# A change to a kernel

A Trainium2 kernel in raw Bass. Each change is traced through the code before it is run; then its result is given, and at the end why.

## The inputs

From the reference program:

~~~python
kernel_name = 'mk_adj_resnorm_d4_adj_r2_6266d7'
~~~

The reference program's inputs, by name, type and shape:

~~~text
x: float32 [64, 128, 256]
adj: float32 [128, 128]
L0_gnn_w3_w: float32 [256, 512]
L0_gnn_w3_b: float32 [256]
L0_gnn_u3_w: float32 [256, 256]
L0_gnn_u3_b: float32 [256]
L0_gnn_w4_w: float32 [256, 512]
L0_gnn_w4_b: float32 [256]
L0_gnn_w5_w: float32 [256, 512]
L0_gnn_w5_b: float32 [256]
L0_gnn_u5_w: float32 [256, 256]
L0_gnn_u5_b: float32 [256]
L1_gnn_Wq: float32 [256, 256]
L1_gnn_Wk: float32 [256, 256]
L1_gnn_Wv: float32 [256, 256]
L2_gnn_w_qkv: float32 [256, 768]
L2_gnn_w_proj: float32 [256, 256]
L2_gnn_b_proj: float32 [256]
L2_gnn_ln_gamma: float32 [256]
L2_gnn_ln_beta: float32 [256]
L3_gnn_W: float32 [256, 256]
L3_gnn_a: float32 [512, 1]
L3_gnn_beta: float32 [1]
~~~

## The kernel

This version passes the check below. Parts that the changes do not touch are left out, as marked.

~~~python
import concourse.bass as bass
from concourse import mybir
from contextlib import ExitStack
F32 = mybir.dt.float32
F16 = mybir.dt.float16
ALU = mybir.AluOpType
ACT = mybir.ActivationFunctionType
AX = mybir.AxisListType
B, N, D, H = 64, 128, 256, 8
P = 128
GB = 4
NG = B // GB
T = GB * N
KC = D // P
HD = D // H
HC = P // HD
ITERS = 3
EPS = 1e-5
W_SCALE = 16.0
ADJ_SCALE = 64.0
NO_EDGE = -1e30
SLOPE = 0.2
GRU_STEPS = ("spread", "keep", "reset", "gated", "fresh", "update", "candidate", "blend", "state", "nodes")
def gru_steps(more):
    out = []
    for it in range(ITERS):
        for s in GRU_STEPS:
            out.append(("gru", s, it))
            if s == "fresh" and it == 0:
                out.append(("gru", "x_keep", it))
            if s == "candidate" and it == ITERS - 1 and more:
                out.append(("gru", "next_x", it))
    return out
def att_steps():
    t = [("ln", 0), ("ln_out", 0), ("x1T", 0), ("x1T", 1), ("q1T", 0), ("q1T", 1), ("v1", 0), ("v1", 1), ("rel", 0)]
    t += [("out1", b) for b in range(GB)] + [("mix1", 0), ("ln", 1), ("ln_out", 1)]
    t += [("x2T", 0), ("x2T", 1), ("q2T", 0), ("q2T", 1), ("k2T", 0), ("k2T", 1), ("v2", 0), ("v2", 1)]
    t += [("score", 0), ("score", 1), ("score", 2), ("score", 3)]
    for b in range(GB):
        t += [("probT", 2 * b), ("probT", 2 * b + 1), ("head_out", b)]
        if b + 2 < GB:
            t += [("score", 2 * b + 4), ("score", 2 * b + 5)]
    t += [("oT", 0), ("oT", 1), ("proj", 0), ("proj", 1)]
    return [("att",) + s for s in t]
def end_steps():
    t = [("ln", 2), ("ln_out", 2), ("mix2", 0), ("ln", 3), ("ln_out", 3), ("x3T", 0), ("x3T", 1)]
    t += [("h3", b) for b in range(GB)]
    t += [("edge", 0), ("edge_soft", 0), ("attT", 0), ("out3", 0), ("out3", 1), ("elu", 0), ("ln", 4), ("ln_out", 4)]
    return [("end",) + s for s in t]
NO_TILE = ("ln", "ln_out", "mix1", "mix2", "edge_soft", "elu")
ATT_TILES = [s[1:] for s in att_steps() if s[1] not in NO_TILE]
END_TILES = [s[1:] for s in end_steps() if s[1] not in NO_TILE]
def _default():
    n = dict(g=len(gru_steps(True)), a=len(att_steps()), e=len(end_steps()))
    return "".join(c for _, c in sorted([((i + 0.5) / n[c], c) for c in "age" for i in range(n[c])]))
MERGE = {e: _default() for e in ("pe", "act", "dve", "pool")}
def body_order(engine, streams):
    steps = {"g": gru_steps(True), "a": att_steps(), "e": end_steps()}
    out = [steps[c].pop(0) for c in MERGE[engine]]
    assert not any(steps.values())
    return [s for s in out if s[0] in streams]
class Signal:
    def __init__(self, ctx, nc, name, per_group, step=1, base=0):
        self.sem = ctx.enter_context(nc.semaphore(name))
        self.per_group, self.step = per_group, step
        self.base = base
    def setup(self, eng):
        eng.sem_inc(self.sem, self.base)
    def at(self, g, k):
        return (g * self.per_group + k) * self.step + self.base
def build(nc, x, adj, w3_w, w3_b, u3_w, u3_b, w4_w, w4_b, w5_w, w5_b, u5_w, u5_b, Wq, Wk, Wv,
          w_qkv, w_proj, b_proj, ln_gamma, ln_beta, W3l, a3l, beta3l, out):
    ctx = ExitStack()
    with ctx:
        def sb(name, shape, dt=F32):
            return ctx.enter_context(nc.sbuf_tensor(name, shape, dt))
        def hilo(name, shape):
            return sb(name + "_hi", shape, F16), sb(name + "_lo", shape, F16)
        def sig(name, per_group, step=1, base=0):
            return Signal(ctx, nc, name, per_group, step, base)
        ident = sb("ident", [P, P])
# ... lines 82 to 90 left out
        WR, WZR, WH = hilo("WR", [P, KC, D]), hilo("WZR", [P, KC, D]), hilo("WH", [P, KC, D])
        UG, UH = hilo("UG", [P, KC, D]), hilo("UH", [P, KC, D])
        WQK, WV1 = hilo("WQK", [P, KC, D]), hilo("WV1", [P, KC, D])
        WQ2, WK2, WV2 = hilo("WQ2", [P, KC, D]), hilo("WK2", [P, KC, D]), hilo("WV2", [P, KC, D])
# ... lines 95 to 98 left out
        xT = sb("xT", [P, KC, T])
        hTs, hNs = hilo("hTs", [P, KC, T]), hilo("hNs", [P, GB, D])
        aTs, rhs_ = hilo("aTs", [P, KC, T]), hilo("rhTs", [P, KC, T])
        t_reset, t_update = sb("t_reset", [P, KC, T]), sb("t_update", [P, KC, T])
        cand, rh2 = sb("cand", [P, KC, T]), sb("rh2", [P, KC, T])
        diff = sb("diff", [P, KC, T])
        gru_out = rh2[:, :, :].rearrange("p c t -> p (c t)").rearrange("p (b d) -> p b d", b=GB)
        y = sb("y", [P, GB, D])
        y_end = sb("y_end", [P, GB, D])
        xs = [sb("x1", [P, GB, D]), sb("x2", [P, GB, D]), sb("x3", [P, GB, D]), y_end]
        xTs, x3Ts = hilo("xTs", [P, KC, T]), hilo("x3Ts", [P, KC, T])
        q1s = hilo("q1s", [P, KC, T])
        vr = hilo("vr", [P, GB, D + N])
        rm = sb("rm", [P, T])
        u1 = sb("u1", [P, GB, D])
# ... lines 114 to 122 left out
        ex = sb("ex", [P, 4, HC * N])
        pTs = hilo("pTs", [P, 2, H, N])
        o_n = sb("o_n", [P, GB, D])
        oTs = q1s
        proj_o = sb("proj_o", [P, GB, D])
        base2 = sb("base2", [P, GB, D])
        ln_o = sb("ln_o", [P, GB, D])
# ... lines 130 to 142 left out
        def bank(name):
            return ctx.enter_context(nc.psum_tensor(name, [P, 512], F32))
        SA = [bank(f"SA{i}") for i in range(2)]
        SG = [bank(f"SG{i}") for i in range(2)]
        ST = [bank(f"ST{i}") for i in range(2)]
        SE = [bank(f"SE{i}") for i in range(2)]
        w_in, consts = sig("w_in", 0, 16), sig("consts", 0)
        prep, wps, whi, wlo = sig("prep", 0), sig("wps", 0), sig("whi", 0), sig("wlo", 0)
        x_loaded = sig("x_loaded", 1, 16)
# ... lines 152 to 157 left out
        z_ps, z_t, c_ps, c_t = (sig(n, 6) for n in ("z_ps", "z_t", "c_ps", "c_t"))
        d_f, u_f, h_new, hN_ps = (sig(n, 6) for n in ("d_f", "u_f", "h_new", "hN_ps"))
        y0 = sig("y0", 2)
        tile_ps, etile_ps = sig("tile_ps", len(ATT_TILES)), sig("etile_ps", len(END_TILES))
        LN_NAMES = (("ln_stats", GB), ("ln_aggr", GB), ("ln_ve", 1), ("ln_rstd", 1), ("ln_out", GB))
        ln_att = {n: sig("att_" + n, 2 * c) for n, c in LN_NAMES}
        ln_end = {n: sig("end_" + n, 3 * c) for n, c in LN_NAMES}
        def ln_sig(name, k):
            s = (ln_att if k < 2 else ln_end)[name]
            return s, (k if k < 2 else k - 2) * s.per_group // (2 if k < 2 else 3)
        x_hi, x_lo = sig("x_hi", 2 * KC), sig("x_lo", 2 * KC)
        x3_hi, x3_lo = sig("x3_hi", KC), sig("x3_lo", KC)
        q1_hi, q1_lo, v1_hi, v1_lo = (sig(n, 2) for n in ("q1_hi", "q1_lo", "v1_hi", "v1_lo"))
        rm_f, rm_hi, rm_lo = (sig(n, 1) for n in ("rm_f", "rm_hi", "rm_lo"))
# ... lines 172 to 181 left out
        presum_f, edge_f, enmax_f, eex_f, erinv_f = (sig("presum_f", 1), sig("edge_f", 2), sig("enmax_f", 1),
                                                    sig("eex_f", 1), sig("erinv_f", 1))
        a3_hi, a3_lo, g3_f, m3_f, e3_f, p3_f, y3_f = (sig("a3_hi", 1), sig("a3_lo", 1), sig("g3_f", GB, base=GB),
                                                      sig("m3_f", 1), sig("e3_f", 1), sig("p3_f", 1), sig("y3_f", 1))
        relu_f, lng_f = sig("relu_f", 1), sig("lng_f", 1)
        stored = sig("stored", 1, 16, base=16)
        TILE = {name: i for tiles in (ATT_TILES, END_TILES) for i, name in enumerate(tiles)}
        FREED = {}
        for c in range(2):
            FREED["x1T", c], FREED["x2T", c], FREED["x3T", c] = (x_lo, c + 1), (x_lo, c + 3), (x3_lo, c + 1)
            FREED["q1T", c], FREED["v1", c] = (q1_lo, c + 1), (v1_lo, c + 1)
            FREED["q2T", c], FREED["k2T", c], FREED["v2", c] = (q2_lo, c + 1), (k2_lo, c + 1), (v2_lo, c + 1)
            FREED["oT", c], FREED["proj", c], FREED["out3", c] = (oT_lo, c + 1), (proj_f, c + 1), (g3_f, 2 * c + 2)
        for b in range(GB):
            FREED["out1", b], FREED["head_out", b], FREED["h3", b] = (n2_f, b + 1), (o_f, b + 1), (h3_f, b + 1)
        for s in range(2 * GB):
            FREED["score", s], FREED["probT", s] = (sm_f, s + 1), (pT_lo, s + 1)
        FREED["rel", 0], FREED["edge", 0], FREED["attT", 0] = (rm_f, 1), (presum_f, 1), (a3_lo, 1)
        def tile(name, k):
            return (ST if (name, k) in ATT_TILES else SE)[TILE[name, k] % 2]
        def tile_full(eng, g, name, k):
            s = tile_ps if (name, k) in ATT_TILES else etile_ps
            eng.wait_ge(s.sem, s.at(g, TILE[name, k] + 1))
        def wait(eng, s, g, k):
            eng.wait_ge(s.sem, s.at(g, k))
        def first(g):
            return isinstance(g, int) and g == 0
        passed = sig("passed", 0)
        def gate(eng, s, g, k):
            wait(eng, s, g, k)
            eng.sem_inc(passed.sem, 1)
        stage = {}
        def staged(name, home, cols):
            stage[name] = home.rearrange("p a b -> p (a b)")[:, 0:KC * cols].rearrange("p (k d) -> p k d", k=KC)
            return stage[name]
        LOADS = [(staged("w3", t_reset, 2 * D), w3_w), (staged("w4", t_update, 2 * D), w4_w),
                 (staged("w5", cand, 2 * D), w5_w), (staged("u3", rh2, D), u3_w), (staged("u5", diff, D), u5_w),
                 (staged("Wq", y_end, D), Wq), (staged("Wk", xs[0], D), Wk), (staged("Wv", xs[1], D), Wv),
                 (staged("wp", h3f, D), w_proj), (staged("wg", y, D), W3l)]
        qkv_home = ex[:, :, :].rearrange("p a b -> p (a b)")[:, 0:KC * 3 * D].rearrange("p (k d) -> p k d", k=KC)
        a_bc = u1[:, 0:2, :]
# ... lines 223 to 226 left out
        N_LOADS = len(LOADS) + 1 + 1 + 5 + 3 + 1 + 2
        PREPARED = {}
        PREP_COUNT = 13
        WT = [(adjT, "adj", ADJ_SCALE, N), (WR, "wr", W_SCALE, D), (WZR, "wzr", W_SCALE, D), (WH, "wh", W_SCALE, D),
              (UG, "u3", W_SCALE, D), (UH, "u5", W_SCALE / 2, D), (WV1, "Wv", W_SCALE, D), (WQK, "qk", W_SCALE, D)]
        WN = [(WQ2, qkv_home[:, :, 0:D], W_SCALE * HD ** -0.5), (WK2, qkv_home[:, :, D:2 * D], W_SCALE),
# ... lines 233 to 236 left out
        def x_of(g, src):
            return src[bass.ds(g * GB, GB)].rearrange("b n d -> n b d")
        def run_all(eng, name, gru, tail):
            def body(g, streams, more=True):
                for kind, step, k in body_order(name, streams):
                    if kind == "gru" and (more or step != "next_x"):
                        gru(step, k, g + 2)
                    if kind == "att":
                        tail(step, k, g + 1)
                    if kind == "end":
                        tail(step, k, g)
            gru("next_x", 0, -1)
            body(-2, ("gru",))
            body(-1, ("gru", "att"))
            with eng.Fori(0, NG - 3) as g:
                body(g, ("gru", "att", "end"))
            body(NG - 3, ("gru", "att", "end"), more=False)
            body(NG - 2, ("att", "end"))
            body(NG - 1, ("end",))
        @block.sync
        def _(sp):
# ... lines 258 to 266 left out
            with nc.allow_non_contiguous_dma("biases, one element per partition"):
# ... lines 268 to 270 left out
                for dst, src in nc_dma:
                    sp.dma_start(dst, src).then_inc(w_in.sem, 16)
            def load_x(g, first=False):
                if not first:
                    wait(sp, x_kept, g - 1, 1)
                    wait(sp, xT_ps, g - 1, KC)
                    wait(sp, hN_lo, g - 1, 2)
                sp.dma_start(x_in[:, :, :], x_of(g, x)).then_inc(x_loaded.sem, 16)
            def stack(g):
                for j in range(HC):
                    for dst, src, parts, lo_done in ((qst, q2s, (0, 0, 1), q2_lo), (kst, k2s, (0, 1, 0), k2_lo)):
                        if j == 0:
                            wait(sp, lo_done, g, 2)
                        for r, part in enumerate(parts):
                            d = dst[HD * r:HD * (r + 1), :, :].rearrange("p (c j) t -> p c j t", j=HC)[:, :, j, :]
                            sp.dma_start(d, src[part][HD * j:HD * (j + 1), :, :]).then_inc(stacked.sem, 16)
            def store(g):
                wait(sp, ln_end["ln_out"], g, 3 * GB)
                sp.dma_start(x_of(g, out), xs[3][:, :, :]).then_inc(stored.sem, 16)
            stored.setup(sp)
            load_x(0, first=True)
            load_x(1)
            load_x(2)
            stack(0)
            with sp.Fori(0, NG - 3) as g:
                load_x(g + 3)
                stack(g + 1)
                store(g)
            for g in (NG - 3, NG - 2):
                stack(g + 1)
                store(g)
            store(NG - 1)
            wait(sp, stored, NG - 1, 1)
        @block.gpsimd
        def _(pool):
# ... lines 306 to 310 left out
            pool.wait_ge(consts.sem, 3)
            def gru(step, it, g):
                k0 = KC * it
                h = xT if it == 0 else hT
                if step == "next_x":
                    for p in range(2):
                        ps = slice(2 * p, 2 * p + 2)
                        wait(pool, hN_hi, g + 1, p + 1)
                        pool.tensor_tensor(hNs[1][:, ps, :], x_in[:, ps, :], hNs[0][:, ps, :], ALU.subtract)\
                            .then_inc(hN_lo.sem, 1)
                    for c in range(KC):
                        wait(pool, hT_hi, g + 1, c + 1)
                        wait(pool, hT0, g + 1, c + 1)
                        pool.tensor_tensor(hTs[1][:, c, :], xT[:, c, :], hTs[0][:, c, :], ALU.subtract)\
                            .then_inc(hT_lo.sem, 1)
                if step == "gated":
                    for c in range(KC):
                        wait(pool, rh_hi, g, k0 + c + 1)
                        pool.tensor_tensor(rhs_[1][:, c, :], rh2[:, c, :], rhs_[0][:, c, :], ALU.subtract)\
                            .then_inc(rh_lo.sem, 1)
                if step == "candidate":
                    for c in range(KC):
                        wait(pool, c_t, g, k0 + c + 1)
                        pool.tensor_tensor(diff[:, c, :], cand[:, c, :], h[:, c, :], ALU.subtract)\
                            .then_inc(d_f.sem, 1)
                if step == "state" and it + 1 < ITERS:
                    for c in range(KC):
                        wait(pool, hT_hi, g, k0 + KC + c + 1)
                        pool.tensor_tensor(hTs[1][:, c, :], hT[:, c, :], hTs[0][:, c, :], ALU.subtract)\
                            .then_inc(hT_lo.sem, 1)
            def tail(step, k, g):
                if step == "ln":
                    s, n = ln_sig("ln_ve", k)
                    wait(pool, s, g, n + 1)
                    pool.tensor_tensor(rstd[:, k, :], vareps[:, k, :], half[:, 0:GB], ALU.pow)\
                        .then_inc(ln_sig("ln_rstd", k)[0].sem, 1)
                if step == "ln" and k == 2:
                    lb = lnbeta_b[:, :].rearrange("p (a d) -> p a d", a=1).broadcast_to([P, GB, D])
                    pool.tensor_tensor(base2[:, :, :], xs[1][:, :, :], lb, ALU.add).then_inc(base_f.sem, 1)
                    wait(pool, proj_f, g, 2)
                    wait(pool, base_f, g, 1)
                    pool.tensor_tensor(base2[:, :, :], base2[:, :, :], proj_o[:, :, :], ALU.add).then_inc(baseo_f.sem, 1)
                if step == "rel":
                    wait(pool, rm_hi, g, 1)
                    pool.tensor_tensor(vr[1][:, :, D:D + N], rm[:, :].rearrange("p (b n) -> p b n", b=GB),
                                       vr[0][:, :, D:D + N], ALU.subtract).then_inc(rm_lo.sem, 1)
                if step == "mix1":
                    wait(pool, n2_f, g, GB)
                    pool.tensor_tensor(rstd[:, 5, :], norm2[:, :], half[:, 0:GB], ALU.pow).then_inc(rn_f.sem, 1)
                if step == "ln_out" and k == 2:
                    wait(pool, ln_end["ln_out"], g, GB)
                    gb = gamma_b[:, :].rearrange("p (a d) -> p a d", a=1).broadcast_to([P, GB, D])
                    pool.tensor_tensor(ln_g[:, :, :], ln_o[:, :, :], gb, ALU.mult).then_inc(lng_f.sem, 1)
                if step == "edge":
                    wait(pool, h3_hi, g, 1)
                    pool.tensor_tensor(h3s[1][:, :, :], h3f[:, :, 0:D], h3s[0][:, :, :], ALU.subtract)\
                        .then_inc(h3_lo.sem, 1)
                    pool.tensor_scalar(bh[:, :, :], h3f[:, :, 0:D], beta_b[:, 0:1], 0.0, ALU.mult, ALU.add)\
                        .then_inc(bh_f.sem, 1)
                if step == "elu":
                    wait(pool, relu_f, g, 1)
                    pool.tensor_tensor(bh[:, :, :], bh[:, :, :], xs[2][:, :, :], ALU.add).then_inc(p3_f.sem, 1)
            pool.wait_ge(w_in.sem, 16 * N_LOADS)
            pool.wait_ge(wlo.sem, len(WT) + len(WN))
            run_all(pool, "pool", gru, tail)
        @block.tensor
        def _(pe):
            def mm3(dst, lhsT, rhs, first, last, again=False):
                pe.matmul(dst, lhsT[0], rhs[0], start=first, stop=False, skip_group_check=again)
                pe.matmul(dst, lhsT[0], rhs[1], start=False, stop=False, skip_group_check=again)
                return pe.matmul(dst, lhsT[1], rhs[0], start=False, stop=last, skip_group_check=again)
            def pair(t, *idx):
                return t[0][idx], t[1][idx]
            def project(dst, w, c, act, first, last, again=False):
                for k in range(KC):
                    r = mm3(dst, pair(w, slice(None), k, slice(c * P, (c + 1) * P)), pair(act, slice(None), k),
                            first and k == 0, last and k == KC - 1, again)
                return r
# ... lines 389 to 392 left out
            for i, (dst, name, _, cols) in enumerate(WT):
# ... lines 394 to 408 left out
                r.then_inc(wps.sem, 1)
            pe.wait_ge(wlo.sem, len(WT) + len(WN))
            def nodes_to_features(banks, src_n, done):
                for c in range(KC):
                    for b in range(GB):
                        r = pe.transpose(banks[c][:, b * N:(b + 1) * N], src_n[:, b, c * P:(c + 1) * P], ident[:, :])
                    r.then_inc(done.sem, 1)
            def gru(step, it, g):
                k0 = KC * it
                if step == "next_x":
                    wait(pe, x_loaded, g + 1, 1)
                    if not (isinstance(g, int) and g == -1):
                        wait(pe, c_t, g, KC * ITERS)
                    for c in range(KC):
                        for b in range(GB):
                            r = pe.transpose(SA[c][:, b * N:(b + 1) * N], x_in[:, b, c * P:(c + 1) * P], ident[:, :])
                        r.then_inc(xT_ps.sem, 1)
                if step == "spread":
                    if it == 0 and not (isinstance(g, int) and g == 0):
                        wait(pe, y0, g - 1, 2)
                    wait(pe, hN_lo, g, k0 + 2)
                    if it == 0:
                        wait(pe, hT0, g, KC)
                    for c in range(KC):
                        for b in range(GB):
                            r = mm3(SA[c][:, b * N:(b + 1) * N], pair(hNs, slice(None), b, slice(c * P, (c + 1) * P)),
                                    (adjT[0][:, :], adjT[1][:, :]), True, True)
                        r.then_inc(a_ps.sem, 1)
                if step == "keep":
                    wait(pe, hT_lo, g, k0 + 2)
                    for c in range(KC):
                        project(SG[c][:, :], UG, c, hTs, True, False)
                if step == "reset":
                    wait(pe, a_lo, g, k0 + 2)
                    for c in range(KC):
                        project(SG[c][:, :], WR, c, aTs, False, True).then_inc(r_ps.sem, 1)
                if step == "fresh":
                    for c in range(KC):
                        project(SA[c][:, :], WH, c, aTs, True, False)
                if step == "update":
                    for c in range(KC):
                        wait(pe, r_t, g, k0 + c + 1)
                        project(SG[c][:, :], WZR, c, aTs, False, True, again=True).then_inc(z_ps.sem, 1)
                if step == "candidate":
                    wait(pe, rh_lo, g, k0 + 2)
                    for c in range(KC):
                        project(SA[c][:, :], UH, c, rhs_, False, True).then_inc(c_ps.sem, 1)
                if step == "nodes":
                    if it + 1 == ITERS and not (isinstance(g, int) and g == NG - 1):
                        wait(pe, hT0, g + 1, KC)
                    wait(pe, c_t, g, k0 + KC)
                    for c in range(KC):
                        wait(pe, h_new, g, k0 + c + 1)
                        for b in range(GB):
                            r = pe.transpose(SA[b // 2][:, (b % 2) * D + c * P:(b % 2) * D + (c + 1) * P],
                                             hT[:, c, b * N:(b + 1) * N], ident[:, :])
                            if c == KC - 1 and b % 2:
                                r.then_inc(hN_ps.sem, 1)
            def free_bank(name, k, g):
                tiles, i = ATT_TILES if (name, k) in ATT_TILES else END_TILES, TILE[name, k]
                if i >= 2:
                    s, n = FREED[tiles[i - 2]]
                    wait(pe, s, g, n)
                elif tiles is END_TILES or not first(g):
                    s, n = FREED[tiles[max(j for j in range(len(tiles)) if j % 2 == i)]]
                    wait(pe, s, g - 1, n)
            def tail(step, k, g):
                if (step, k) not in TILE:
                    return
                free_bank(step, k, g)
                t = tile(step, k)
                if step in ("x1T", "x2T", "x3T"):
                    layer = int(step[1]) - 1
                    s, n = ln_sig("ln_out", (0, 1, 3)[layer])
                    wait(pe, s, g, n + GB)
                    for b in range(GB):
                        r = pe.transpose(t[:, b * N:(b + 1) * N], xs[layer][:, b, k * P:(k + 1) * P], ident[:, :])
                elif step in ("q1T", "q2T", "k2T"):
                    wait(pe, x_lo, g, 2 if step == "q1T" else 4)
                    r = project(t[:, :], dict(q1T=WQK, q2T=WQ2, k2T=WK2)[step], k, xTs, True, True)
                elif step in ("v1", "v2"):
                    w = WV1 if step == "v1" else WV2
                    for b in range(2):
                        bb = 2 * k + b
                        for kk in range(KC):
                            r = mm3(t[:, b * D:(b + 1) * D], pair(xTs, slice(None), kk, slice(bb * N, (bb + 1) * N)),
                                    pair(w, slice(None), kk), kk == 0, kk == KC - 1)
                elif step == "rel":
                    wait(pe, q1_lo, g, 2)
                    for b in range(GB):
                        cols = slice(b * N, (b + 1) * N)
                        for kk in range(KC):
                            r = mm3(t[:, cols], pair(xTs, slice(None), kk, cols), pair(q1s, slice(None), kk, cols),
                                    kk == 0, kk == KC - 1)
                elif step == "out1":
                    wait(pe, v1_lo, g, 2)
                    wait(pe, rm_lo, g, 1)
                    r = mm3(t[:, 0:D + N], pair(vr, slice(None), k, slice(D, D + N)), pair(vr, slice(None), k), True, True)
                elif step == "score":
                    b, half_ = k // 2, k % 2
# ... lines 509 to 534 left out
                elif step == "h3":
                    wait(pe, x3_lo, g, 2)
                    for kk in range(KC):
                        r = mm3(t[:, 0:D + 2], pair(x3Ts, slice(None), kk, slice(k * N, (k + 1) * N)),
# ... lines 539 to 548 left out
                elif step == "out3":
                    wait(pe, a3_lo, g, 1)
                    wait(pe, h3_lo, g, 1)
                    for b in range(2):
                        bb = 2 * k + b
                        r = mm3(t[:, b * D:(b + 1) * D], pair(aT3, slice(None), bb), pair(h3s, slice(None), bb), True, True)
                r.then_inc((tile_ps if (step, k) in ATT_TILES else etile_ps).sem, 1)
            run_all(pe, "pe", gru, tail)
        @block.scalar
        def _(act):
            def scaled(dst, src_, scale, done):
                act.activation(dst, src_, ACT.Copy, scale=scale).then_inc(done.sem, 1)
            for i, (dst, _, scale, cols) in enumerate(WT):
# ... lines 562 to 568 left out
            for dst, src_, scale in WN:
                scaled(dst[0][:, :, :], src_[:, :, :], scale, whi)
            act.wait_ge(wlo.sem, len(WT) + len(WN))
            def gru(step, it, g):
                k0 = KC * it
                if step == "next_x":
                    if not (isinstance(g, int) and g == -1):
                        wait(act, a_ps, g, KC * ITERS)
                    wait(act, x_loaded, g + 1, 1)
                    for p in range(2):
                        act.activation(hNs[0][:, 2 * p:2 * p + 2, :], x_in[:, 2 * p:2 * p + 2, :], ACT.Copy)\
                            .then_inc(hN_hi.sem, 1)
                    for c in range(KC):
                        wait(act, xT_ps, g + 1, c + 1)
                        act.activation(hTs[0][:, c, :], SA[c][:, :], ACT.Copy).then_inc(hT_hi.sem, 1)
                    for c in range(KC):
                        act.activation(xT[:, c, :], SA[c][:, :], ACT.Copy).then_inc(hT0.sem, 1)
                if step == "x_keep":
                    if not (isinstance(g, int) and g == 0):
                        wait(act, y0, g - 1, 2)
                    act.activation(x_keep[:, :, :], x_in[:, :, :], ACT.Copy).then_inc(x_kept.sem, 1)
                if step == "spread":
                    for c in range(KC):
                        wait(act, a_ps, g, k0 + c + 1)
                        scaled(aTs[0][:, c, :], SA[c][:, :], 1 / ADJ_SCALE, a_hi)
                if step == "reset":
                    for c in range(KC):
                        wait(act, r_ps, g, k0 + c + 1)
                        act.activation(t_reset[:, c, :], SG[c][:, :], ACT.Tanh, bias=gru_bias[:, 0, c:c + 1],
                                       scale=0.5 / W_SCALE).then_inc(r_t.sem, 1)
                if step == "update":
                    for c in range(KC):
                        wait(act, z_ps, g, k0 + c + 1)
                        act.activation(t_update[:, c, :], SG[c][:, :], ACT.Tanh, bias=gru_bias[:, 1, c:c + 1],
                                       scale=0.5 / W_SCALE).then_inc(z_t.sem, 1)
                if step == "candidate":
                    for c in range(KC):
                        wait(act, c_ps, g, k0 + c + 1)
                        act.activation(cand[:, c, :], SA[c][:, :], ACT.Tanh, bias=gru_bias[:, 2, c:c + 1],
                                       scale=1 / W_SCALE).then_inc(c_t.sem, 1)
                if step == "state" and it + 1 < ITERS:
                    for c in range(KC):
                        wait(act, h_new, g, k0 + c + 1)
                        act.activation(hTs[0][:, c, :], hT[:, c, :], ACT.Copy).then_inc(hT_hi.sem, 1)
                if step == "nodes" and it + 1 < ITERS:
                    for p in range(2):
                        wait(act, hN_ps, g, k0 + p + 1)
                        act.activation(hNs[0][:, 2 * p:2 * p + 2, :], SA[p][:, :].rearrange("p (b d) -> p b d", b=2),
                                       ACT.Copy).then_inc(hN_hi.sem, 1)
            def tail(step, k, g):
                if step in ("head_out", "proj", "out3"):
                    return
                if (step, k) in TILE:
                    t = tile(step, k)
                    if step not in ("rel", "score"):
                        tile_full(act, g, step, k)
                pairs = slice(2 * k, 2 * k + 2)
                if step in ("x1T", "x2T"):
                    scaled(xTs[0][:, k, :], t[:, :], 1.0, x_hi)
                elif step == "x3T":
                    scaled(x3Ts[0][:, k, :], t[:, :], 1.0, x3_hi)
                elif step == "q1T":
                    scaled(q1s[0][:, k, :], t[:, :], 1 / W_SCALE, q1_hi)
                elif step == "v1":
                    scaled(vr[0][:, pairs, 0:D], t[:, :].rearrange("p (b d) -> p b d", b=2), 1 / W_SCALE, v1_hi)
                elif step == "rel":
# ... lines 635 to 679 left out
        def _(dve):
            def low(dst, src_, scale, hi, done):
                dve.scalar_tensor_tensor(out=dst, in0=src_, scalar=scale, in1=hi, op0=ALU.mult, op1=ALU.subtract)\
                    .then_inc(done.sem, 1)
# ... lines 684 to 716 left out
            for i, (dst, src_, scale) in enumerate(WN):
                dve.wait_ge(whi.sem, len(WT) + i + 1)
                low(dst[1][:, :, :], src_[:, :, :], scale, dst[0][:, :, :], wlo)
            dve.wait_ge(wlo.sem, len(WT) + len(WN))
            def gru(step, it, g):
                k0 = KC * it
                h = xT if it == 0 else hT
                if step == "spread":
                    for c in range(KC):
                        wait(dve, a_hi, g, k0 + c + 1)
                        low(aTs[1][:, c, :], SA[c][:, :], 1 / ADJ_SCALE, aTs[0][:, c, :], a_lo)
                if step == "gated":
                    if it == 0 and not first(g):
                        wait(dve, ln_att["ln_out"], g - 1, GB)
                    for c in range(KC):
                        wait(dve, r_t, g, k0 + c + 1)
                        dve.scalar_tensor_tensor(out=rh2[:, c, :], in0=t_reset[:, c, :], scalar=1.0, in1=h[:, c, :],
                                                 op0=ALU.add, op1=ALU.mult).then_inc(rh_f.sem, 1)
                        wait(dve, rh_f, g, k0 + c + 1)
                        dve.tensor_copy(rhs_[0][:, c, :], rh2[:, c, :]).then_inc(rh_hi.sem, 1)
                if step == "blend":
                    for c in range(KC):
                        wait(dve, d_f, g, k0 + c + 1)
                        wait(dve, z_t, g, k0 + c + 1)
                        dve.scalar_tensor_tensor(out=diff[:, c, :], in0=t_update[:, c, :], scalar=1.0,
                                                 in1=diff[:, c, :], op0=ALU.add, op1=ALU.mult).then_inc(u_f.sem, 1)
                        wait(dve, u_f, g, k0 + c + 1)
                        dve.scalar_tensor_tensor(out=hT[:, c, :], in0=diff[:, c, :], scalar=0.5, in1=h[:, c, :],
                                                 op0=ALU.mult, op1=ALU.add).then_inc(h_new.sem, 1)
                if step == "nodes":
                    for p in range(2):
                        ps = slice(2 * p, 2 * p + 2)
                        t = SA[p][:, :].rearrange("p (b d) -> p b d", b=2)
                        if it + 1 < ITERS:
                            wait(dve, hN_hi, g, k0 + 2 + p + 1)
                            dve.tensor_tensor(hNs[1][:, ps, :], t, hNs[0][:, ps, :], ALU.subtract)\
                                .then_inc(hN_lo.sem, 1)
                        else:
                            wait(dve, x_kept, g, 1)
                            wait(dve, hN_ps, g, k0 + p + 1)
                            dve.tensor_tensor(gru_out[:, ps, :], t, x_keep[:, ps, :], ALU.add).then_inc(y0.sem, 1)
            norm_of = ((gru_out, xs[0]), (y, xs[1]), (proj_o, ln_o), (y_end, xs[2]), (y_end, xs[3]))
            norm_in = ((y0, 2), (y1_f, GB), (proj_f, 2), (y2_f, 1), (y3_f, 1))
            def tail(step, k, g):
                t = tile(step, k) if (step, k) in TILE else None
                pairs = slice(2 * k, 2 * k + 2)
                if step == "ln":
# ... lines 764 to 771 left out
                    wait(dve, ag, g, n + GB)
                    dve.tensor_scalar(vareps[:, k, :], meanvar[:, k, :, 1], EPS, None, ALU.add)\
                        .then_inc(ln_sig("ln_ve", k)[0].sem, 1)
                elif step == "ln_out":
                    if k == 1 and not first(g):
                        wait(dve, base_f, g - 1, 1)
                    s, n = ln_sig("ln_rstd", k)
                    wait(dve, s, g, n + 1)
                    src_, dst = norm_of[k]
                    for b in range(GB):
                        dve.tensor_scalar(dst[:, b, :], src_[:, b, :], meanvar[:, k, b, 0:1], rstd[:, k, b:b + 1],
                                          ALU.subtract, ALU.mult).then_inc(ln_sig("ln_out", k)[0].sem, 1)
                elif step == "x3T":
                    wait(dve, x3_hi, g, k + 1)
                    low(x3Ts[1][:, k, :], t[:, :], 1.0, x3Ts[0][:, k, :], x3_lo)
                elif step in ("x1T", "x2T"):
                    wait(dve, x_hi, g, 2 * (int(step[1]) - 1) + k + 1)
                    low(xTs[1][:, k, :], t[:, :], 1.0, xTs[0][:, k, :], x_lo)
                elif step == "q1T":
                    wait(dve, q1_hi, g, k + 1)
                    low(q1s[1][:, k, :], t[:, :], 1 / W_SCALE, q1s[0][:, k, :], q1_lo)
                elif step == "v1":
                    wait(dve, v1_hi, g, k + 1)
                    low(vr[1][:, pairs, 0:D], t[:, :].rearrange("p (b d) -> p b d", b=2), 1 / W_SCALE,
# ... lines 796 to 809 left out
                elif step == "mix1":
                    wait(dve, rn_f, g, 1)
                    for b in range(GB):
                        dve.scalar_tensor_tensor(out=y[:, b, :], in0=u1[:, b, :], scalar=rstd[:, 5, b:b + 1],
                                                 in1=xs[0][:, b, :], op0=ALU.mult, op1=ALU.add).then_inc(y1_f.sem, 1)
                elif step == "q2T":
                    wait(dve, q2_hi, g, k + 1)
# ... lines 817 to 852 left out
                elif step == "proj":
                    if not first(g):
                        wait(dve, baseo_f, g - 1, 1)
                        wait(dve, ln_end["ln_out"], g - 1, GB)
                    tile_full(dve, g, step, k)
                    bb = bproj_b[:, :].rearrange("p (a d) -> p a d", a=1).broadcast_to([P, 2, D])
# ... lines 859 to 869 left out
                elif step == "edge_soft":
# ... lines 871 to 873 left out
                    dve.scalar_tensor_tensor(out=edge[:, :], in0=presum[:, :], scalar=SLOPE, in1=presum[:, :],
                                             op0=ALU.mult, op1=ALU.max).then_inc(edge_f.sem, 1)
                    wait(dve, edge_f, g, 1)
                    dve.tensor_tensor(ev, ev, ab, ALU.mult).then_inc(edge_f.sem, 1)
# ... lines 878 to 894 left out
                elif step == "elu":
                    wait(dve, g3_f, g, GB)
                    dve.tensor_scalar(m3[:, :, :], g3[:, :, :], 0.0, None, ALU.min).then_inc(m3_f.sem, 1)
                    wait(dve, p3_f, g, 1)
                    wait(dve, e3_f, g, 1)
                    dve.scalar_tensor_tensor(out=y_end[:, :, :], in0=e3[:, :, :], scalar=-1.0, in1=bh[:, :, :],
                                             op0=ALU.add, op1=ALU.add).then_inc(y3_f.sem, 1)
            run_all(dve, "dve", gru, tail)
_INS = ['x', 'adj', 'L0_gnn_w3_w', 'L0_gnn_w3_b', 'L0_gnn_u3_w', 'L0_gnn_u3_b', 'L0_gnn_w4_w', 'L0_gnn_w4_b',
# ... lines 904 to 906 left out
def kernel(**inputs):
# ... lines 908 to 913 left out
    for name in _INS:
        a = _np.ascontiguousarray(inputs[name])
        arrays[f"in_{name}"] = a
        args.append(nc.dram_tensor(f"in_{name}", a.shape, _mybir.dt.from_np(a.dtype), kind="ExternalInput").ap())
    args.append(nc.dram_tensor("out_x", (B, N, D), F32, kind="ExternalOutput").ap())
# ... lines 919 to 922 left out
~~~

## The check

Each version is built for the chip and then run in the instruction-level simulator with its race detector on. The run must end, and the outputs must be finite and agree with the reference within bounds. A version can fail by a data race, a semaphore race, a deadlock, NaN or inf, wrong values, a read of memory that it has not written, or a refusal by the build. The simulator fills memory that was never written with NaN and refuses most reads of bytes that still belong to an earlier tile.

## Change 1, to the kernel above

~~~diff
--- before.py
+++ after.py
@@ -31,31 +31,35 @@
             if s == "candidate" and it == ITERS - 1 and more:
                 out.append(("gru", "next_x", it))
     return out
-def att_steps():
+def lin_steps():
     t = [("ln", 0), ("ln_out", 0), ("x1T", 0), ("x1T", 1), ("q1T", 0), ("q1T", 1), ("v1", 0), ("v1", 1), ("rel", 0)]
     t += [("out1", b) for b in range(GB)] + [("mix1", 0), ("ln", 1), ("ln_out", 1)]
-    t += [("x2T", 0), ("x2T", 1), ("q2T", 0), ("q2T", 1), ("k2T", 0), ("k2T", 1), ("v2", 0), ("v2", 1)]
+    return [("lin",) + s for s in t]
+def att_steps():
+    t = [("x2T", 0), ("x2T", 1), ("q2T", 0), ("q2T", 1), ("k2T", 0), ("k2T", 1), ("v2", 0), ("v2", 1)]
     t += [("score", 0), ("score", 1), ("score", 2), ("score", 3)]
     for b in range(GB):
         t += [("probT", 2 * b), ("probT", 2 * b + 1), ("head_out", b)]
         if b + 2 < GB:
             t += [("score", 2 * b + 4), ("score", 2 * b + 5)]
-    t += [("oT", 0), ("oT", 1), ("proj", 0), ("proj", 1)]
+    t += [("oT", 0), ("oT", 1), ("proj", 0), ("proj", 1), ("base", 0)]
     return [("att",) + s for s in t]
 def end_steps():
     t = [("ln", 2), ("ln_out", 2), ("mix2", 0), ("ln", 3), ("ln_out", 3), ("x3T", 0), ("x3T", 1)]
     t += [("h3", b) for b in range(GB)]
     t += [("edge", 0), ("edge_soft", 0), ("attT", 0), ("out3", 0), ("out3", 1), ("elu", 0), ("ln", 4), ("ln_out", 4)]
     return [("end",) + s for s in t]
-NO_TILE = ("ln", "ln_out", "mix1", "mix2", "edge_soft", "elu")
+NO_TILE = ("ln", "ln_out", "mix1", "mix2", "edge_soft", "elu", "base")
+LIN_TILES = [s[1:] for s in lin_steps() if s[1] not in NO_TILE]
 ATT_TILES = [s[1:] for s in att_steps() if s[1] not in NO_TILE]
 END_TILES = [s[1:] for s in end_steps() if s[1] not in NO_TILE]
+MERGE = {}
 def _default():
-    n = dict(g=len(gru_steps(True)), a=len(att_steps()), e=len(end_steps()))
-    return "".join(c for _, c in sorted([((i + 0.5) / n[c], c) for c in "age" for i in range(n[c])]))
+    n = dict(g=len(gru_steps(True)), a=len(att_steps()), e=len(end_steps()), l=len(lin_steps()))
+    return "".join(c for _, c in sorted([((i + 0.5) / n[c] + (.1 if c == "l" else 0), c) for c in "eagl" for i in range(n[c])]))
 MERGE = {e: _default() for e in ("pe", "act", "dve", "pool")}
 def body_order(engine, streams):
-    steps = {"g": gru_steps(True), "a": att_steps(), "e": end_steps()}
+    steps = {"g": gru_steps(True), "l": lin_steps(), "a": att_steps(), "e": end_steps()}
     out = [steps[c].pop(0) for c in MERGE[engine]]
     assert not any(steps.values())
     return [s for s in out if s[0] in streams]
@@ -101,12 +105,12 @@
         aTs, rhs_ = hilo("aTs", [P, KC, T]), hilo("rhTs", [P, KC, T])
         t_reset, t_update = sb("t_reset", [P, KC, T]), sb("t_update", [P, KC, T])
         cand, rh2 = sb("cand", [P, KC, T]), sb("rh2", [P, KC, T])
-        diff = sb("diff", [P, KC, T])
+        diff = cand
         gru_out = rh2[:, :, :].rearrange("p c t -> p (c t)").rearrange("p (b d) -> p b d", b=GB)
         y = sb("y", [P, GB, D])
         y_end = sb("y_end", [P, GB, D])
         xs = [sb("x1", [P, GB, D]), sb("x2", [P, GB, D]), sb("x3", [P, GB, D]), y_end]
-        xTs, x3Ts = hilo("xTs", [P, KC, T]), hilo("x3Ts", [P, KC, T])
+        x1Ts, x2Ts, x3Ts = hilo("x1Ts", [P, KC, T]), hilo("x2Ts", [P, KC, T]), hilo("x3Ts", [P, KC, T])
         q1s = hilo("q1s", [P, KC, T])
         vr = hilo("vr", [P, GB, D + N])
         rm = sb("rm", [P, T])
@@ -123,7 +127,7 @@
         ex = sb("ex", [P, 4, HC * N])
         pTs = hilo("pTs", [P, 2, H, N])
         o_n = sb("o_n", [P, GB, D])
-        oTs = q1s
+        oTs = x2Ts
         proj_o = sb("proj_o", [P, GB, D])
         base2 = sb("base2", [P, GB, D])
         ln_o = sb("ln_o", [P, GB, D])
@@ -145,7 +149,7 @@
         SA = [bank(f"SA{i}") for i in range(2)]
         SG = [bank(f"SG{i}") for i in range(2)]
         ST = [bank(f"ST{i}") for i in range(2)]
-        SE = [bank(f"SE{i}") for i in range(2)]
+        SL, SE = [bank("SL")], [bank("SE")]
         w_in, consts = sig("w_in", 0, 16), sig("consts", 0)
         prep, wps, whi, wlo = sig("prep", 0), sig("wps", 0), sig("whi", 0), sig("wlo", 0)
         x_loaded = sig("x_loaded", 1, 16)
@@ -158,14 +162,16 @@
         z_ps, z_t, c_ps, c_t = (sig(n, 6) for n in ("z_ps", "z_t", "c_ps", "c_t"))
         d_f, u_f, h_new, hN_ps = (sig(n, 6) for n in ("d_f", "u_f", "h_new", "hN_ps"))
         y0 = sig("y0", 2)
-        tile_ps, etile_ps = sig("tile_ps", len(ATT_TILES)), sig("etile_ps", len(END_TILES))
+        lin_ps, att_ps, end_ps = (sig("lin_ps", len(LIN_TILES)), sig("att_ps", len(ATT_TILES)),
+                                  sig("end_ps", len(END_TILES)))
         LN_NAMES = (("ln_stats", GB), ("ln_aggr", GB), ("ln_ve", 1), ("ln_rstd", 1), ("ln_out", GB))
-        ln_att = {n: sig("att_" + n, 2 * c) for n, c in LN_NAMES}
+        ln_lin = {n: sig("lin_" + n, 2 * c) for n, c in LN_NAMES}
         ln_end = {n: sig("end_" + n, 3 * c) for n, c in LN_NAMES}
         def ln_sig(name, k):
-            s = (ln_att if k < 2 else ln_end)[name]
+            s = (ln_lin if k < 2 else ln_end)[name]
             return s, (k if k < 2 else k - 2) * s.per_group // (2 if k < 2 else 3)
-        x_hi, x_lo = sig("x_hi", 2 * KC), sig("x_lo", 2 * KC)
+        x1_hi, x1_lo = sig("x1_hi", KC), sig("x1_lo", KC)
+        x2_hi, x2_lo = sig("x2_hi", KC), sig("x2_lo", KC)
         x3_hi, x3_lo = sig("x3_hi", KC), sig("x3_lo", KC)
         q1_hi, q1_lo, v1_hi, v1_lo = (sig(n, 2) for n in ("q1_hi", "q1_lo", "v1_hi", "v1_lo"))
         rm_f, rm_hi, rm_lo = (sig(n, 1) for n in ("rm_f", "rm_hi", "rm_lo"))
@@ -185,10 +191,12 @@
                                                       sig("m3_f", 1), sig("e3_f", 1), sig("p3_f", 1), sig("y3_f", 1))
         relu_f, lng_f = sig("relu_f", 1), sig("lng_f", 1)
         stored = sig("stored", 1, 16, base=16)
-        TILE = {name: i for tiles in (ATT_TILES, END_TILES) for i, name in enumerate(tiles)}
+        TILE = {name: (i, tiles, banks, s) for tiles, banks, s in
+                ((LIN_TILES, SL, lin_ps), (ATT_TILES, ST, att_ps), (END_TILES, SE, end_ps))
+                for i, name in enumerate(tiles)}
         FREED = {}
         for c in range(2):
-            FREED["x1T", c], FREED["x2T", c], FREED["x3T", c] = (x_lo, c + 1), (x_lo, c + 3), (x3_lo, c + 1)
+            FREED["x1T", c], FREED["x2T", c], FREED["x3T", c] = (x1_lo, c + 1), (x2_lo, c + 1), (x3_lo, c + 1)
             FREED["q1T", c], FREED["v1", c] = (q1_lo, c + 1), (v1_lo, c + 1)
             FREED["q2T", c], FREED["k2T", c], FREED["v2", c] = (q2_lo, c + 1), (k2_lo, c + 1), (v2_lo, c + 1)
             FREED["oT", c], FREED["proj", c], FREED["out3", c] = (oT_lo, c + 1), (proj_f, c + 1), (g3_f, 2 * c + 2)
@@ -198,10 +206,11 @@
             FREED["score", s], FREED["probT", s] = (sm_f, s + 1), (pT_lo, s + 1)
         FREED["rel", 0], FREED["edge", 0], FREED["attT", 0] = (rm_f, 1), (presum_f, 1), (a3_lo, 1)
         def tile(name, k):
-            return (ST if (name, k) in ATT_TILES else SE)[TILE[name, k] % 2]
+            i, _, banks, _ = TILE[name, k]
+            return banks[i % len(banks)]
         def tile_full(eng, g, name, k):
-            s = tile_ps if (name, k) in ATT_TILES else etile_ps
-            eng.wait_ge(s.sem, s.at(g, TILE[name, k] + 1))
+            i, _, _, s = TILE[name, k]
+            eng.wait_ge(s.sem, s.at(g, i + 1))
         def wait(eng, s, g, k):
             eng.wait_ge(s.sem, s.at(g, k))
         def first(g):
@@ -215,7 +224,7 @@
             stage[name] = home.rearrange("p a b -> p (a b)")[:, 0:KC * cols].rearrange("p (k d) -> p k d", k=KC)
             return stage[name]
         LOADS = [(staged("w3", t_reset, 2 * D), w3_w), (staged("w4", t_update, 2 * D), w4_w),
-                 (staged("w5", cand, 2 * D), w5_w), (staged("u3", rh2, D), u3_w), (staged("u5", diff, D), u5_w),
+                 (staged("w5", cand, 2 * D), w5_w), (staged("u3", rh2, D), u3_w), (staged("u5", xs[2], D), u5_w),
                  (staged("Wq", y_end, D), Wq), (staged("Wk", xs[0], D), Wk), (staged("Wv", xs[1], D), Wv),
                  (staged("wp", h3f, D), w_proj), (staged("wg", y, D), W3l)]
         qkv_home = ex[:, :, :].rearrange("p a b -> p (a b)")[:, 0:KC * 3 * D].rearrange("p (k d) -> p k d", k=KC)
@@ -239,18 +248,19 @@
         def run_all(eng, name, gru, tail):
             def body(g, streams, more=True):
                 for kind, step, k in body_order(name, streams):
-                    if kind == "gru" and (more or step != "next_x"):
-                        gru(step, k, g + 2)
-                    if kind == "att":
-                        tail(step, k, g + 1)
-                    if kind == "end":
-                        tail(step, k, g)
+                    if kind == "gru":
+                        if more or step != "next_x":
+                            gru(step, k, g + 3)
+                    else:
+                        tail(step, k, g + dict(lin=2, att=1, end=0)[kind])
             gru("next_x", 0, -1)
-            body(-2, ("gru",))
-            body(-1, ("gru", "att"))
-            with eng.Fori(0, NG - 3) as g:
-                body(g, ("gru", "att", "end"))
-            body(NG - 3, ("gru", "att", "end"), more=False)
+            body(-3, ("gru",))
+            body(-2, ("gru", "lin"))
+            body(-1, ("gru", "lin", "att"))
+            with eng.Fori(0, NG - 4) as g:
+                body(g, ("gru", "lin", "att", "end"))
+            body(NG - 4, ("gru", "lin", "att", "end"), more=False)
+            body(NG - 3, ("lin", "att", "end"))
             body(NG - 2, ("att", "end"))
             body(NG - 1, ("end",))
         @block.sync
@@ -291,12 +301,13 @@
             load_x(0, first=True)
             load_x(1)
             load_x(2)
+            load_x(3)
             stack(0)
-            with sp.Fori(0, NG - 3) as g:
-                load_x(g + 3)
+            with sp.Fori(0, NG - 4) as g:
+                load_x(g + 4)
                 stack(g + 1)
                 store(g)
-            for g in (NG - 3, NG - 2):
+            for g in (NG - 4, NG - 3, NG - 2):
                 stack(g + 1)
                 store(g)
             store(NG - 1)
@@ -344,9 +355,13 @@
                     wait(pool, s, g, n + 1)
                     pool.tensor_tensor(rstd[:, k, :], vareps[:, k, :], half[:, 0:GB], ALU.pow)\
                         .then_inc(ln_sig("ln_rstd", k)[0].sem, 1)
-                if step == "ln" and k == 2:
+                if step == "base":
+                    if not first(g):
+                        wait(pool, y3_f, g - 1, 1)
+                    wait(pool, ln_lin["ln_out"], g, 2 * GB)
                     lb = lnbeta_b[:, :].rearrange("p (a d) -> p a d", a=1).broadcast_to([P, GB, D])
                     pool.tensor_tensor(base2[:, :, :], xs[1][:, :, :], lb, ALU.add).then_inc(base_f.sem, 1)
+                if step == "ln" and k == 2:
                     wait(pool, proj_f, g, 2)
                     wait(pool, base_f, g, 1)
                     pool.tensor_tensor(base2[:, :, :], base2[:, :, :], proj_o[:, :, :], ALU.add).then_inc(baseo_f.sem, 1)
@@ -465,12 +480,12 @@
                             if c == KC - 1 and b % 2:
                                 r.then_inc(hN_ps.sem, 1)
             def free_bank(name, k, g):
-                tiles, i = ATT_TILES if (name, k) in ATT_TILES else END_TILES, TILE[name, k]
-                if i >= 2:
-                    s, n = FREED[tiles[i - 2]]
+                i, tiles, banks, _ = TILE[name, k]
+                if i >= len(banks):
+                    s, n = FREED[tiles[i - len(banks)]]
                     wait(pe, s, g, n)
                 elif tiles is END_TILES or not first(g):
-                    s, n = FREED[tiles[max(j for j in range(len(tiles)) if j % 2 == i)]]
+                    s, n = FREED[tiles[max(j for j in range(len(tiles)) if j % len(banks) == i)]]
                     wait(pe, s, g - 1, n)
             def tail(step, k, g):
                 if (step, k) not in TILE:
@@ -484,21 +499,22 @@
                     for b in range(GB):
                         r = pe.transpose(t[:, b * N:(b + 1) * N], xs[layer][:, b, k * P:(k + 1) * P], ident[:, :])
                 elif step in ("q1T", "q2T", "k2T"):
-                    wait(pe, x_lo, g, 2 if step == "q1T" else 4)
-                    r = project(t[:, :], dict(q1T=WQK, q2T=WQ2, k2T=WK2)[step], k, xTs, True, True)
+                    wait(pe, x1_lo if step == "q1T" else x2_lo, g, KC)
+                    r = project(t[:, :], dict(q1T=WQK, q2T=WQ2, k2T=WK2)[step], k,
+                                x1Ts if step == "q1T" else x2Ts, True, True)
                 elif step in ("v1", "v2"):
-                    w = WV1 if step == "v1" else WV2
+                    w, xt = (WV1, x1Ts) if step == "v1" else (WV2, x2Ts)
                     for b in range(2):
                         bb = 2 * k + b
                         for kk in range(KC):
-                            r = mm3(t[:, b * D:(b + 1) * D], pair(xTs, slice(None), kk, slice(bb * N, (bb + 1) * N)),
+                            r = mm3(t[:, b * D:(b + 1) * D], pair(xt, slice(None), kk, slice(bb * N, (bb + 1) * N)),
                                     pair(w, slice(None), kk), kk == 0, kk == KC - 1)
                 elif step == "rel":
                     wait(pe, q1_lo, g, 2)
                     for b in range(GB):
                         cols = slice(b * N, (b + 1) * N)
                         for kk in range(KC):
-                            r = mm3(t[:, cols], pair(xTs, slice(None), kk, cols), pair(q1s, slice(None), kk, cols),
+                            r = mm3(t[:, cols], pair(x1Ts, slice(None), kk, cols), pair(q1s, slice(None), kk, cols),
                                     kk == 0, kk == KC - 1)
                 elif step == "out1":
                     wait(pe, v1_lo, g, 2)
@@ -552,7 +568,7 @@
                     for b in range(2):
                         bb = 2 * k + b
                         r = mm3(t[:, b * D:(b + 1) * D], pair(aT3, slice(None), bb), pair(h3s, slice(None), bb), True, True)
-                r.then_inc((tile_ps if (step, k) in ATT_TILES else etile_ps).sem, 1)
+                r.then_inc(TILE[step, k][3].sem, 1)
             run_all(pe, "pe", gru, tail)
         @block.scalar
         def _(act):
@@ -623,8 +639,10 @@
                     if step not in ("rel", "score"):
                         tile_full(act, g, step, k)
                 pairs = slice(2 * k, 2 * k + 2)
-                if step in ("x1T", "x2T"):
-                    scaled(xTs[0][:, k, :], t[:, :], 1.0, x_hi)
+                if step == "x1T":
+                    scaled(x1Ts[0][:, k, :], t[:, :], 1.0, x1_hi)
+                elif step == "x2T":
+                    scaled(x2Ts[0][:, k, :], t[:, :], 1.0, x2_hi)
                 elif step == "x3T":
                     scaled(x3Ts[0][:, k, :], t[:, :], 1.0, x3_hi)
                 elif step == "q1T":
@@ -727,7 +745,7 @@
                         low(aTs[1][:, c, :], SA[c][:, :], 1 / ADJ_SCALE, aTs[0][:, c, :], a_lo)
                 if step == "gated":
                     if it == 0 and not first(g):
-                        wait(dve, ln_att["ln_out"], g - 1, GB)
+                        wait(dve, ln_lin["ln_out"], g - 1, GB)
                     for c in range(KC):
                         wait(dve, r_t, g, k0 + c + 1)
                         dve.scalar_tensor_tensor(out=rh2[:, c, :], in0=t_reset[:, c, :], scalar=1.0, in1=h[:, c, :],
@@ -775,6 +793,7 @@
                 elif step == "ln_out":
                     if k == 1 and not first(g):
                         wait(dve, base_f, g - 1, 1)
+                        wait(dve, x2_lo, g - 1, KC)
                     s, n = ln_sig("ln_rstd", k)
                     wait(dve, s, g, n + 1)
                     src_, dst = norm_of[k]
@@ -784,9 +803,12 @@
                 elif step == "x3T":
                     wait(dve, x3_hi, g, k + 1)
                     low(x3Ts[1][:, k, :], t[:, :], 1.0, x3Ts[0][:, k, :], x3_lo)
-                elif step in ("x1T", "x2T"):
-                    wait(dve, x_hi, g, 2 * (int(step[1]) - 1) + k + 1)
-                    low(xTs[1][:, k, :], t[:, :], 1.0, xTs[0][:, k, :], x_lo)
+                elif step == "x1T":
+                    wait(dve, x1_hi, g, k + 1)
+                    low(x1Ts[1][:, k, :], t[:, :], 1.0, x1Ts[0][:, k, :], x1_lo)
+                elif step == "x2T":
+                    wait(dve, x2_hi, g, k + 1)
+                    low(x2Ts[1][:, k, :], t[:, :], 1.0, x2Ts[0][:, k, :], x2_lo)
                 elif step == "q1T":
                     wait(dve, q1_hi, g, k + 1)
                     low(q1s[1][:, k, :], t[:, :], 1 / W_SCALE, q1s[0][:, k, :], q1_lo)
~~~

### Trace

1. Hunks, in order.
- `lin_steps` is split out of `att_steps`; `("base", 0)` is added at the end of att; `LIN_TILES` is new; `_default` gains stream `l` with a `.1` offset; `body_order` gains `l`.
- `diff = cand`; `xTs` becomes `x1Ts` and `x2Ts`; `oTs = x2Ts` (was `q1s`).
- PSUM: `SE[0..1]` becomes `SL = [bank("SL")]`, `SE = [bank("SE")]`.
- Semaphores: `lin_ps/att_ps/end_ps`, `ln_lin`, `x1_hi/x1_lo/x2_hi/x2_lo`.
- `TILE`, `FREED`, `tile`, `tile_full`, `free_bank` become per-stream.
- Stage `u5` moves from `diff` to `xs[2]`.
- `run_all`: gru g+3, lin g+2, att g+1, end g; `Fori(0, NG - 4)`.
- sync: `load_x(3)` is added, and the loop is shortened.
- pool: `base2 = xs[1] + lnbeta` moves to step `base`, with waits on `y3_f` and `ln_lin["ln_out"]`.
- PE, act and dve use the new buffers; dve `gated` waits `ln_lin["ln_out"]`; `ln_out` k=1 also waits `x2_lo`.

2. Space. `diff` was KC*T*4 = 4096 bytes per partition and goes. `xTs` (2 x 2048 bytes) becomes two such pairs, which adds 4096. The net is 0. PSUM stays at SA 2, SG 2, ST 2, SL 1, SE 1 = 8 banks.

3. Trip counts, NG = 16. The bodies are -3 (gru 0), -2 (gru 1, lin 0), -1 (gru 2, lin 1, att 0), Fori 0..11 (gru 3..14), 12 (gru 15, no `next_x`; lin 14, att 13, end 12), 13 (lin 15, att 14, end 13), 14 (att 15, end 14), 15 (end 15). Each stream covers 0..15 once. On sync, loads are 0..3 then 4..15; stacks are 0, 1..12, then 13..15; stores are 0..11, 12..14, then 15. The counts agree.

4. `diff = cand`. Act writes `cand[:, c]` and raises `c_t`; pool waits `c_t` and subtracts `h` in place, raising `d_f`; dve waits `d_f`, updates in place, waits `u_f`, reads it for `hT` and raises `h_new`. Does act's next write of `cand` wait for that read? Within a group, act's own `state` step waits `h_new`. After it=2, PE `nodes` waits `h_new`, then issues the next group's matmuls, whose `r_ps` act waits on before its next candidate. This closes on `wait(pe, h_new, g, k0 + c + 1)`.

5. `oTs = x2Ts`. Could act overwrite `x2Ts` while q2T/k2T/v2 still read it? Act writes after the oT tile is full, and PE matmuls complete in program order (the Trainium skill's tensor-engine page), so those readers are done. The next group's x2T evacuation likewise follows a PE transpose issued after proj. This closes on `tile_full(act, g, step, k)`.

6. Stage `u5` in `xs[2]`: 512 of 1024 columns are used. The first compute write to `xs[2]` is end(0) `ln_out` 3, after every engine's `wlo` wait. Other staging homes (the lines after `a_bc`) are left out, as are the weight-preparation lines that may use banks; nothing is claimed about them.

7. The merge order, computed with real numbers. gru has 3*10 + 1 + 1 = 32 steps. lin has 9 + 4 + 3 = 16. att has 8 + 4 + 12 + 4 + 5 = 33. end has 7 + 4 + 8 = 19. Keys are (i + 0.5)/n, plus 0.1 for `l`.
- gru: spread .016, keep .047, reset .078, gated(it 0) index 3: 3.5/32 = .109, fresh .141, x_keep .172.
- lin: ln 0: .031 + .1 = .131; ln_out 0: 1.5/16 + .1 = .194; ln 1: 1.006; ln_out 1: 1.069.
- att: x2T .015 and .045; score 0 at .258; base 32.5/33 = .985.
- end: ln 2 at .026; elu 16.5/19 = .868.
`MERGE = {e: _default() ...}` gives this one order to all four engines.

8. New waits in dve `ln_out` k=1 for group g+2: `base_f` at g+1 and `x2_lo` at g+1, both raised in the same body. dve itself raises `x2_lo` at .045, ahead of 1.069. Pool raises `base_f` at .985, after waiting `y3_f` of group g (dve elu, .868). All come earlier, so there is no cycle here. Base(0) skips its `y3_f` wait through `first(g)`.

9. sync: `load_x(3)` precedes `stack(0)` and needs `x_kept` of group 2, raised by act at .172 of body -1. The scores that need `stack(0)` come at .258. The queue order itself makes no cycle.

10. dve `gated`: `if it == 0 and not first(g): wait(dve, ln_lin["ln_out"], g - 1, GB)`. It guards `rh2`, which is also `gru_out`, read by `ln_out` 0. Does dve reach the increment before the wait? In body -3, gru(0) is `first`, so there is no wait. In body -2, streams are gru g=1 and lin g=0. dve reaches gated for g=1 at .109 and waits `ln_lin["ln_out"].at(0, 4)` = (0*8 + 4)*1 + 0 = 4.

11. Who raises that semaphore? Only `.then_inc(ln_sig("ln_out", k)[0].sem, 1)` in dve's tail step `ln_out` with k < 2. For lin(0), k=0, that stands at .194 of the same body, after gated on the same in-order engine. No earlier body contains lin: body -3 has only `("gru",)`. The semaphore is 0 and dve is the only engine that can raise it.

12. Can the passing order explain a way round? There, `("ln_out", 0)` led `att_steps`, whose 45 steps gave key 1.5/45 = .033, ahead of gated at .109. With 16 lin steps and the `.1` offset, the key .194 falls behind. In the printed code nothing reassigns `MERGE` after its definition, and `body_order` pops strictly in that string's order. dve blocks itself.

13. Consequence: no `rh_hi` for group 1, so pool `gated`, PE `candidate` and act `candidate` of group 1 never proceed. sync stalls in `load_x(2)` or `load_x(3)`, or in `stack(0)`. Nothing is stored.

14. Weighing. Before the stall only the weight preparation and group 0's GRU run; their changed accesses (`cand` in place, `u5` in `xs[2]`) showed no fault in the printed lines. The certain fault on every schedule is dve's wait for 4 on the `lin_ln_out` semaphore, ahead of its own increments, in body -2. The forecast is a deadlock.

Verdict before the run: it deadlocks (chance of passing: 3 in 100).

### Result

The version deadlocked.

~~~text
DeadlockException: Deadlock detected!
simulate(): machine quiescent with 61 timeline(s) still parked — deadlock:
  core 0 I-1146: parked on SemWait { wait: SyncWait { sync_type: semaphore, id: 121, ant_name: Some("rh_lo"), wait_mode: sem_ge_imm, wait_value: Some(8), wait_reg: None }, receive_overhead_ns: 29 }
  core 0 I-339: parked on SemWait { w
~~~

## Trying a fix

Steps 10 to 13 found it. The message's `rh_lo` wait for 8 is PE's `candidate`, it 0, group 1: 1*6 + 2, taking the likely six per group of the left-out definition. The `.1` put `ln_out` 0 behind `gated`. The message is cut after I-339.

~~~diff
--- before.py
+++ after.py
@@ -57,5 +57,5 @@
 def _default():
     n = dict(g=len(gru_steps(True)), a=len(att_steps()), e=len(end_steps()), l=len(lin_steps()))
-    return "".join(c for _, c in sorted([((i + 0.5) / n[c] + (.1 if c == "l" else 0), c) for c in "eagl" for i in range(n[c])]))
+    return "".join(c for _, c in sorted([((i + 0.5) / n[c], c) for c in "eagl" for i in range(n[c])]))
 MERGE = {e: _default() for e in ("pe", "act", "dve", "pool")}
 def body_order(engine, streams):
~~~

`ln_out` 0 moves to 1.5/16 = .094, ahead of `gated` at .109, so dve raises the four counts before waiting. The new risk is `ln_out` 1 at .969, which waits for pool's `base` at .985. Between them pool has no work that needs dve, and `y3_f` comes at .868, so no cycle closes. Space and counts stay. A hidden race in left-out lines is the remaining risk. Chance of passing: 82 in 100.

The patched version passed the check.

The run confirms that the order caused the deadlock; the patched version was not run on a chip. The patch cures the fault and gives up only the `.1` delay of the lin stream. It brings `ln_out` 1 at .969 ahead of `base` at .985, so dve now waits there for pool. Dropping the offset changes all four engines' orders. Pool's matters as well as dve's: with the `.1`, pool's `ln` 0 at .131 stood behind its `gated` at .109, which waits for dve's `rh_hi`, while dve's `ln_out` 0 waits for that `ln`. Moving `ln_out` 0 in dve's order alone would have left a cycle between the two.

## Why change 1 failed

The deciding rule is in the code: in one in-order stream, a wait must not stand before the sole increment that it needs. The passing kernel was protected because `("ln_out", 0)` of `att_steps` had key 1.5/48 = .031, ahead of `gated`. The Trainium skill's page on PSUM calls VectorE's queue strict FIFO, so a chip would hang too (not run).

The trace in hindsight. Steps 10 and 11 decided it, with step 7's keys.

Step 12 is false: "whose 45 steps gave key 1.5/45 = .033". The old `att_steps` has 9 + 4 + 3 + 8 + 4 + 16 + 4 = 48 steps, so the key is .031; the conclusion stands.

Step 14 is false: "only the weight preparation and group 0's GRU run". Group 1's `spread`, `reset` and `update` run as well, since `r_t` does not depend on the blocked wait.

Step 8 counts `base_f` among the new waits of `ln_out` k=1; the diff adds only the `x2_lo` wait there, and its finding of no cycle stands.

Step 13 left sync's stall open. act's `x_keep` for group 1 needs only `y0` of group 0, so `load_x(2)` passes and `load_x(3)`, which needs group 2, is the likely stall.

The patched version keeps the buffer sharing of steps 4 to 6 and passed, so the simulator raised no fault there, nor in the left-out lines that step 6 set aside.

To carry over. When a software-pipelined kernel's step-merge keys are shifted, compute each wait's position against its increment in the first body where the wait is not skipped, on the same engine and through the other engines' orders on which that increment depends.
